# The GpSimd bias and residual schedule over the node groups in finish_attention

A Trainium2 kernel in raw Bass, reviewed for correctness before it was run.

## The reference

~~~python
import numpy as np
import jax
import jax.numpy as jnp
def _softmax(x, axis=-1):
    return jax.nn.softmax(x, axis=axis)
def _gelu(x):
    return jax.nn.gelu(x, approximate=True)
def _silu(x):
    return jax.nn.silu(x)
def _sigmoid(x):
    return jax.nn.sigmoid(x)
def _layernorm(x, axis=-1, eps=1e-05):
    m = jnp.mean(x, axis=axis, keepdims=True)
    v = jnp.var(x, axis=axis, keepdims=True)
    return (x - m) / jnp.sqrt(v + eps)
def _scatter_add(tgt, idx, src, axis=0):
    return tgt.at[idx].add(src)
def _segment_sum(src, seg, n):
    return jax.ops.segment_sum(src, seg, n)
kernel_name = 'mk_gnn_preln_d2_gnn_r8_91cdb6'
def setup_inputs(seed: int=0):
    np.random.seed(seed)
    _w = jnp.asarray
    def _rec_inputs():
        import jax
        import jax.numpy as jnp
        _gk = jax.random.key(seed)
        x = -0.000202 + 1 * jax.random.normal(jax.random.fold_in(_gk, 1), (6250, 128), jnp.float32)
        _s = jax.random.randint(jax.random.fold_in(_gk, 2), (100000,), 0, 6250, jnp.int32)
        _d = jax.random.randint(jax.random.fold_in(_gk, 3), (100000,), 0, 6250, jnp.int32)
        _loop = jnp.arange(6250, dtype=jnp.int32)
        src = jnp.concatenate([_s, _d, _loop])
        dst = jnp.concatenate([_d, _s, _loop])
        _o = jnp.argsort(dst, stable=True)
        src = src[_o]
        dst = dst[_o]
        edge_attr_50 = jax.random.uniform(jax.random.fold_in(_gk, 11), (206250, 50), jnp.float32, 0.0, 1)
        edge_type_3 = jax.random.randint(jax.random.fold_in(_gk, 13), (206250,), 0, 3, jnp.int32)
        node_type_3 = jax.random.randint(jax.random.fold_in(_gk, 14), (6250,), 0, 3, jnp.int32)
        return (x, src, dst, edge_attr_50, edge_type_3, node_type_3)
    x, src, dst, edge_attr_50, edge_type_3, node_type_3 = _rec_inputs()
    def _L0_gnn_setup():
        import jax, jax.numpy as jnp
        import numpy as np
        N = 6250
        E = 100000
        IN_C = 128
        OUT_C = 128
        N_TYPES = 3
        NEG_SLOPE = 0.2
        key = jax.random.key(seed)
        ks = jax.random.split(key, 10)
        x = jax.random.normal(ks[0], (N, IN_C), dtype=jnp.float32)
        edge_index = jax.random.randint(ks[1], (2, E), 0, N, dtype=jnp.int32)
        edge_type = jax.random.randint(ks[2], (E,), 0, N_TYPES, dtype=jnp.int32)
        node_type = jax.random.randint(ks[3], (N,), 0, 3, dtype=jnp.int32)
        s = 1.0 / np.sqrt(IN_C)
        emb_table = jax.random.normal(ks[4], (3, IN_C), dtype=jnp.float32)
        W = jax.random.normal(ks[5], (N_TYPES, IN_C, OUT_C), dtype=jnp.float32) * s
        att_src = jax.random.normal(ks[6], (N_TYPES, OUT_C), dtype=jnp.float32) * s
        att_dst = jax.random.normal(ks[7], (N_TYPES, OUT_C), dtype=jnp.float32) * s
        bias = jax.random.normal(ks[8], (N_TYPES, OUT_C), dtype=jnp.float32) * 0.01
        return {'x': x, 'edge_index': edge_index, 'edge_type': edge_type, 'node_type': node_type, 'emb_table': emb_table, 'W': W, 'att_src': att_src, 'att_dst': att_dst, 'bias': bias}
    _L0_gnn_all = _L0_gnn_setup()
    _L0_gnn_in = {k: v for k, v in _L0_gnn_all.items() if k in ('emb_table', 'W', 'att_src', 'att_dst', 'bias')}
    del _L0_gnn_all
    def _L1_gnn_setup():
        import jax, jax.numpy as jnp
        import numpy as np
        N_NODES = 6250
        N_EDGES = 200000
        HIDDEN = 128
        N_RBF = 50
        def _linear_init(key, fan_in, fan_out):
            kw, kb = jax.random.split(key)
            bound = 1.0 / np.sqrt(fan_in)
            W = jax.random.uniform(kw, (fan_in, fan_out), minval=-bound, maxval=bound, dtype=jnp.float32)
            b = jax.random.uniform(kb, (fan_out,), minval=-bound, maxval=bound, dtype=jnp.float32)
            return (W, b)
        key = jax.random.key(seed)
        ks = jax.random.split(key, 9)
        x = jax.random.normal(ks[0], (N_NODES, HIDDEN), dtype=jnp.float32)
        edge_index = jax.random.randint(ks[1], (2, N_EDGES), 0, N_NODES, dtype=jnp.int32)
        edge_attr = jax.random.uniform(ks[2], (N_EDGES, N_RBF), dtype=jnp.float32)
        fW1, fb1 = _linear_init(ks[3], N_RBF, HIDDEN)
        fW2, fb2 = _linear_init(ks[4], HIDDEN, HIDDEN)
        dW, db = _linear_init(ks[5], HIDDEN, HIDDEN)
        uW1, ub1 = _linear_init(ks[6], HIDDEN, HIDDEN)
        uW2, ub2 = _linear_init(ks[7], HIDDEN, HIDDEN)
        return {'x': x, 'edge_index': edge_index, 'edge_attr': edge_attr, 'fW1': fW1, 'fb1': fb1, 'fW2': fW2, 'fb2': fb2, 'dW': dW, 'db': db, 'uW1': uW1, 'ub1': ub1, 'uW2': uW2, 'ub2': ub2}
    _L1_gnn_all = _L1_gnn_setup()
    _L1_gnn_in = {k: v for k, v in _L1_gnn_all.items() if k in ('fW1', 'fb1', 'fW2', 'fb2', 'dW', 'db', 'uW1', 'ub1', 'uW2', 'ub2')}
    del _L1_gnn_all
    return {'x': x, 'src': src, 'dst': dst, 'edge_attr_50': edge_attr_50, 'edge_type_3': edge_type_3, 'node_type_3': node_type_3, 'L0_gnn_emb_table': _L0_gnn_in['emb_table'], 'L0_gnn_W': _L0_gnn_in['W'], 'L0_gnn_att_src': _L0_gnn_in['att_src'], 'L0_gnn_att_dst': _L0_gnn_in['att_dst'], 'L0_gnn_bias': _L0_gnn_in['bias'], 'L1_gnn_fW1': _L1_gnn_in['fW1'], 'L1_gnn_fb1': _L1_gnn_in['fb1'], 'L1_gnn_fW2': _L1_gnn_in['fW2'], 'L1_gnn_fb2': _L1_gnn_in['fb2'], 'L1_gnn_dW': _L1_gnn_in['dW'], 'L1_gnn_db': _L1_gnn_in['db'], 'L1_gnn_uW1': _L1_gnn_in['uW1'], 'L1_gnn_ub1': _L1_gnn_in['ub1'], 'L1_gnn_uW2': _L1_gnn_in['uW2'], 'L1_gnn_ub2': _L1_gnn_in['ub2']}
def reference(x, src, dst, edge_attr_50, edge_type_3, node_type_3, L0_gnn_emb_table, L0_gnn_W, L0_gnn_att_src, L0_gnn_att_dst, L0_gnn_bias, L1_gnn_fW1, L1_gnn_fb1, L1_gnn_fW2, L1_gnn_fb2, L1_gnn_dW, L1_gnn_db, L1_gnn_uW1, L1_gnn_ub1, L1_gnn_uW2, L1_gnn_ub2):
    import jax
    import jax.numpy as jnp
    def _L0_gnn_ref(x, edge_index, edge_type, node_type, emb_table, W, att_src, att_dst, bias):
        import jax, jax.numpy as jnp
        import numpy as np
        N = 6250
        E = 100000
        IN_C = 128
        OUT_C = 128
        N_TYPES = 3
        NEG_SLOPE = 0.2
        n = x.shape[0]
        x = x + emb_table[node_type]
        src, dst = (edge_index[0], edge_index[1])
        out_sum = jnp.zeros((n, OUT_C), dtype=x.dtype)
        for t in range(N_TYPES):
            xw = x @ W[t]
            a_s = xw @ att_src[t]
            a_d = xw @ att_dst[t]
            mask = edge_type == t
            e_raw = jax.nn.leaky_relu(a_s[src] + a_d[dst], NEG_SLOPE)
            e_self = jax.nn.leaky_relu(a_s + a_d, NEG_SLOPE)
            e_masked = jnp.where(mask, e_raw, -jnp.inf)
            m = jnp.maximum(jax.ops.segment_max(e_masked, dst, num_segments=n), e_self)
            m = jax.lax.stop_gradient(m)
            w_edge = jnp.where(mask, jnp.exp(e_raw - m[dst]), 0.0)
            w_self = jnp.exp(e_self - m)
            denom = jax.ops.segment_sum(w_edge, dst, num_segments=n) + w_self
            num = jax.ops.segment_sum(w_edge[:, None] * xw[src], dst, num_segments=n) + w_self[:, None] * xw
            out_sum = out_sum + num / denom[:, None] + bias[t]
        return out_sum
    def _L1_gnn_ref(x, edge_index, edge_attr, fW1, fb1, fW2, fb2, dW, db, uW1, ub1, uW2, ub2):
        import jax, jax.numpy as jnp
        import numpy as np
        N_NODES = 6250
        N_EDGES = 200000
        HIDDEN = 128
        N_RBF = 50
        def _linear_init(key, fan_in, fan_out):
            kw, kb = jax.random.split(key)
            bound = 1.0 / np.sqrt(fan_in)
            W = jax.random.uniform(kw, (fan_in, fan_out), minval=-bound, maxval=bound, dtype=jnp.float32)
            b = jax.random.uniform(kb, (fan_out,), minval=-bound, maxval=bound, dtype=jnp.float32)
            return (W, b)
        src, dst = (edge_index[0], edge_index[1])
        filters = jax.nn.silu(edge_attr @ fW1 + fb1) @ fW2 + fb2
        messages = (x[src] @ dW + db) * filters
        aggregated = jax.ops.segment_sum(messages, dst, num_segments=x.shape[0])
        upd = jax.nn.silu(aggregated @ uW1 + ub1) @ uW2 + ub2
        return x + upd
    edge_index = jnp.stack([src, dst])
    h = jnp.maximum(_layernorm(x, axis=-1), 0.0)
    x = x + _L0_gnn_ref(h, edge_index, edge_type_3, node_type_3, L0_gnn_emb_table, L0_gnn_W, L0_gnn_att_src, L0_gnn_att_dst, L0_gnn_bias)
    h = jnp.maximum(_layernorm(x, axis=-1), 0.0)
    x = x + _L1_gnn_ref(h, edge_index, edge_attr_50, L1_gnn_fW1, L1_gnn_fb1, L1_gnn_fW2, L1_gnn_fb2, L1_gnn_dW, L1_gnn_db, L1_gnn_uW1, L1_gnn_ub1, L1_gnn_uW2, L1_gnn_ub2)
    return x
_drawn_inputs = setup_inputs
def setup_inputs(seed=0):
    import zlib
    import numpy as np
    out = dict(_drawn_inputs(seed))
    spreads = {}
    factors = {'edge_attr_50': 5.857,
     'L0_gnn_bias': 5.754,
     'L1_gnn_db': 5.845,
     'L1_gnn_ub1': 8.0,
     'L1_gnn_ub2': 3.478}
    for name, (base, spread) in spreads.items():
        noise = np.random.default_rng([zlib.crc32(name.encode()), seed]).standard_normal(out[name].shape)
        drawn = base * np.exp(spread * noise) if base else spread * noise
        out[name] = jnp.asarray(drawn.astype(out[name].dtype))
    for name, factor in factors.items():
        out[name] = (out[name] * factor).astype(out[name].dtype)
    return out
~~~

## The kernel before

This version deadlocked:

~~~text
DeadlockException: Deadlock detected!
simulate(): machine quiescent with 31 timeline(s) still parked — deadlock:
  core 0 I-3702: parked on SemWait { wait: SyncWait { sync_type: semaphore, id: 210, ant_name: Some("fa_hdc"), wait_mode: sem_ge_imm, wait_value: Some(5), wait_reg: None }, receive_overhead_ns: 0 }
  core 0 I-3741: parked on SemWait { wait: SyncWait { sync_type: semaphore, id: 205, ant_name: Some("fa_relu"), wait_mode: sem_ge_imm, wait_value: Some(12), wait_reg: None }, receive_overhead_ns: 35 }
  core 0 I-4025: parked on DeviceAcquire { device: Engine { engine: PE, component: WAIT_STAGE }, role: OTHER, parts: DeviceParts { mask: 65535, mode: 0 } }
  core 0 I-4025: parked on SemWait { wait: SyncWait { sync_type: semaphore, id: 199, ant_name: Some("fa_part"), wait_mode: sem_ge_imm, wait_value: Some(131), wait_reg: None }, receive_overhead_ns: 29 }
  core 0 I-4026: parked on DeviceAcquire { device: Engine { engine: PE, component: WAIT_STAGE }, role: OTHER, parts: DeviceParts { mask: 65535, mode: 0 } }
  core 0 I-4027: parked on DeviceAcquire { device: Engine { engine: PE, component: WAIT_STAGE }, role: OTHER, parts: DeviceParts { mask: 65535, mode: 0 } }
  core 0 I-4029: parked on DeviceAcquire { device: Engine { engine: PE, component: WAIT_STAGE }, role: OTHER, parts: DeviceParts { mask: 65535, mode: 0 } }
  core 0 I-4030: parked on DeviceAcquire { device: Engine { engine: PE, component: WAIT_STAGE }, role: OTHER, parts: DeviceParts { mask: 65535, mode: 0 } }
[cut]
~~~

Parts that the change does not touch are left out, as marked.

~~~python
import numpy as np
import concourse.bass as bass
from concourse import mybir
from contextlib import ExitStack
N, D, NT, RBF = 6250, 128, 3, 50
E = 206250
P = 128
CH = 6
UE = CH * P
SL = 6
NU = -(-E // (UE * SL)) * SL
TURNS = NU // SL
UNITS = -(-E // UE)
REST = UNITS - (TURNS - 1) * SL
REST_CH = -(-(E - (UNITS - 1) * UE) // P)
EP = NU * UE
W = 32
KEYS = NT * W
G = 7
TILES = -(-N // P)
GROUPS = TILES // G
GN = G * P
NP = TILES * P
NW = NP + W
PASSES = NP // W
ROW = D + 1 + NT
TQ = NU // 3
SLOPE = 0.2
EPS = 1e-5
STEP = 2.0 ** 50
assert TILES % G == 0 and TQ <= P and GN // 2 <= 512
fp32, bf16 = mybir.dt.float32, mybir.dt.bfloat16
i32, u16 = mybir.dt.int32, mybir.dt.uint16
ALU, ACT, AX = mybir.AluOpType, mybir.ActivationFunctionType, mybir.AxisListType
# ... lines 35 to 37 left out
class Held:
    def __init__(self, nc, ctx):
        sb = lambda name, shape, dt=fp32: ctx.enter_context(nc.sbuf_tensor(name, shape, dt))
# ... lines 41 to 76 left out
def prepare(nc, h, a, acc, state, typ, table, project):
    with ExitStack() as ctx:
        sb = lambda name, shape, dt=fp32: ctx.enter_context(nc.sbuf_tensor("pr_" + name, shape, dt))
        pb = lambda name, n=1024: ctx.enter_context(nc.psum_tensor("pr_" + name, [P, n], fp32))
        sem = lambda name: ctx.enter_context(nc.semaphore("pr_" + name))
# ... lines 82 to 297 left out
STEPS = 8
# ... lines 299 to 337 left out
def chunks_of(i, s):
    return REST_CH if isinstance(i, int) and i == TURNS - 1 and s == REST - 1 else CH
def landed_by(r, i, s):
    if s >= REST:
# ... lines 342 to 344 left out
LOAD = 3
LOADS = SL // LOAD
# ... lines 347 to 383 left out
XS = 6
assert XS == SL
def attention_edges(nc, h, a, acc, state, typ, table, project):
    with ExitStack() as ctx:
        sb = lambda name, shape, dt=fp32: ctx.enter_context(nc.sbuf_tensor("ae_" + name, shape, dt))
        pb = lambda name, n=512: ctx.enter_context(nc.psum_tensor("ae_" + name, [P, n], fp32))
        sem = lambda name: ctx.enter_context(nc.semaphore("ae_" + name))
# ... lines 391 to 408 left out
        HALF = CH // 2 * KEYS
# ... lines 410 to 440 left out
        def _(act):
# ... lines 442 to 448 left out
            with act.Fori(0, pass_count(act, h)) as r:
# ... lines 450 to 475 left out
                def turn(i, first, count):
                    for s in range(count):
                        n = r * UNITS + i * SL + s + 1
                        lag1, lag2, lag3 = (not (first and s < k) for k in (1, 2, 3))
                        if lag1:
                            uppers(n - 1)
                        elsewhere(s, i * SL + s)
                        if lag3:
                            copy_sums(n - 3, first and s == 3)
                        if lag2:
                            exps(n - 2, s - 2)
                        raw(n, s, first and s == 0)
                        if lag2:
                            rescales(s - 2)
# ... lines 490 to 505 left out
        def _(pe):
# ... lines 507 to 517 left out
            with pe.Fori(0, pass_count(pe, h)) as r:
# ... lines 519 to 548 left out
                def turn(i, first, count):
                    base = bases(nc, mybir.EngineType.PE, h, i * SL, count)
                    for s in range(count):
                        n = r * UNITS + i * SL + s + 1
                        lag1, lag2, lag3 = (not (first and s < k) for k in (1, 2, 3))
                        if lag2:
                            highest_row(n - 2)
                        if lag3:
                            sums(n - 3, s - 3, range(0, CH // 2), first and s == 3)
                        if lag2:
                            maxima(n - 2, s - 2)
                        targets(n, base[s], first and s == 0)
                        if lag3:
                            sums(n - 3, s - 3, range(CH // 2, CH), False)
                            back(n - 3, first and s == 3)
                        if lag1:
                            turned(n - 1)
# ... lines 566 to 570 left out
                highest_row(n - 1)
                sums(n - 2, slot(UNITS - 3), range(CH), False)
                maxima(n - 1, before)
                turned(n)
                back(n - 2, False)
                highest_row(n)
                sums(n - 1, before, range(CH), False)
                maxima(n, last)
                back(n - 1, False)
                sums(n, last, range(REST_CH), False, REST_CH)
                back(n, False)
            pe.wait_ge(project.loaded, 48)
            pe.wait_ge(merged, 1)
            for j in range(RING):
                project.tile(nc, acc, j)
        @block.vector
        def _(dve):
            nc.vector.memset(rise[:, :, :], 0.0).then_inc(rise_zero, 1)
            with dve.Fori(0, pass_count(dve, h)) as r:
                def types(unit):
                    of = typ[:, bass.ds(unit, 1), :].rearrange("p o c -> p (o c)")
                    nc.vector.tensor_tensor(oh3[:, :, :], of.unsqueeze(2).to_broadcast([P, CH, NT]),
                                            h.iota[:, 0:NT].unsqueeze(1).to_broadcast([P, CH, NT]), ALU.is_equal).then_inc(s_oh, 1)
                def score(n, s, i):
                    dve.wait_ge(gathered[s], landed_by(r, i, s))
                    dve.wait_ge(s_oh, n)
                    nc.vector.tensor_tensor(pick[:, :, :], oh3[:, :, :], xg[:, s % XS, :, D + 1:ROW], ALU.mult).then_inc(s_pick, 1)
                    dve.wait_ge(s_pick, n)
                    nc.vector.tensor_reduce(out=sc[:, s % 2, :], in_=pick[:, :, :], op=ALU.add, axis=AX.X).then_inc(s_score, 1)
                def mask(n, s):
                    dve.wait_ge(s_raw, n)
                    nc.vector.scalar_tensor_tensor(out=scores, in0=off[:, s % 2, :, :].rearrange("p (h c) k -> p h (c k)", h=2), scalar=-1.0,
                                                   in1=scores, op0=ALU.mult, op1=ALU.add).then_inc(s_masked, 1)
                def leaky(n, s):
                    dve.wait_ge(s_upper, n)
                    nc.vector.scalar_tensor_tensor(out=by_half[s % 3], in0=scores, scalar=SLOPE, in1=upper[:, :].rearrange("p (h k) -> p h k", h=2),
                                                   op0=ALU.mult, op1=ALU.add).then_inc(s_leaky, 1)
                def highest(n, s):
                    dve.wait_ge(s_leaky, n)
                    nc.vector.tensor_reduce(out=high[:, :], in_=by_chunk[s % 3].rearrange("p c k -> p k c"), op=ALU.max, axis=AX.X).then_inc(s_high, 1)
                def highest_key(n):
                    dve.wait_ge(s_turned, n)
                    nc.vector.tensor_reduce(out=high_k[:, :], in_=ps_tz[0:KEYS, 0:P], op=ALU.max, axis=AX.X).then_inc(s_highk, 1)
                def raise_max(n, base):
                    m = state[32:33, :, bass.ds(base, W)]
                    new, fall = rise[32:33, 0, :], rise[32:33, 1, :]
                    dve.wait_ge(s_z, n)
                    nc.vector.tensor_tensor(kv(new), kv(ps_z[32:33, 0:KEYS]), m, ALU.max).then_inc(s_new, 1)
                    dve.wait_ge(s_new, n)
                    nc.vector.tensor_tensor(kv(fall), kv(new), m, ALU.subtract).then_inc(s_rise, 1)
                    dve.wait_ge(s_rise, n)
                    nc.vector.tensor_tensor(m, m, kv(new), ALU.max)
                def subtract(n, s):
                    dve.wait_ge(s_less, n)
                    nc.vector.tensor_tensor(by_chunk[s % 3], by_chunk[s % 3], less_max[s % 2].unsqueeze(1).to_broadcast([P, CH, KEYS]),
                                            ALU.add).then_inc(s_sub, 1)
                def scale(n, s, base, fresh, final):
                    win = bass.ds(base, W)
                    dve.wait_ge(s_rescale, n)
                    if not fresh:
                        dve.wait_ge(s_den, n - 1)
                    nc.vector.tensor_tensor(acc[:, :, win], acc[:, :, win], kv(rescale[s % 2]), ALU.mult)
                    last = nc.vector.tensor_tensor(state[64:65, :, win], state[64:65, :, win], kv(rescale[s % 2][64:65, :]), ALU.mult)
                    if final:
                        last.then_inc(s_scaled, 1)
                def add_sums(n, base, final):
                    win = bass.ds(base, W)
                    if final:
                        dve.wait_ge(s_scaled, 2 * r + final)
                    dve.wait_ge(s_back, n)
                    nc.vector.tensor_tensor(acc[:, :, win], acc[:, :, win], kv(ps_a[:, 0:KEYS]), ALU.add)
                    nc.vector.tensor_tensor(state[64:65, :, win], state[64:65, :, win], kv(ps_a[64:65, KEYS:2 * KEYS]), ALU.add).then_inc(s_den, 1)
                def step(n, s, i, unit, base, stages, fresh, late=0):
                    look, chain, weigh, rescaled, merge = (k in stages for k in range(5))
                    if weigh:
                        highest_key(n - 2)
                    if look:
                        types(unit)
                        score(n, s, i)
                    if weigh:
                        raise_max(n - 2, base(2))
                    if chain:
                        mask(n - 1, s - 1)
                    if merge:
                        add_sums(n - 4, base(4), max(late - 2, 0))
                    if rescaled:
                        scale(n - 3, s - 3, base(3), fresh and s == 3, late > 1)
                    if chain:
                        leaky(n - 1, s - 1)
                    if weigh:
                        subtract(n - 2, s - 2)
                    if chain:
                        highest(n - 1, s - 1)
                def turn(i, first, count):
                    back = 0 if first else 4
                    base = bases(nc, mybir.EngineType.DVE, h, i * SL - back, count - 2 + back)
                    for s in range(count):
                        step(r * UNITS + i * SL + s + 1, s, i, i * SL + s, lambda k: base[s + back - k],
                             [k for k in range(5) if not first or k <= s], first)
                start_pass(nc, dve, h, r, steps, key_ready, begun, rel, typ, less_key[:, :, :])
                with dve.If(r < 1), dve.Fori(0, GROUPS) as g:
                    dve.wait_ge(row_out, NT * g + 2 * NT)
                    own = state[32:33, :, bass.ds(g * GN, GN)]
                    nc.vector.scalar_tensor_tensor(out=own, in0=own, scalar=SLOPE, in1=own, op0=ALU.mult, op1=ALU.max).then_inc(row_max, 1)
                turns(dve, turn)
                base = bases(nc, mybir.EngineType.DVE, h, UNITS - 4, 4)
                for q in range(4):
                    step((r + 1) * UNITS + q + 1, slot(UNITS) + q, None, None, lambda k: base[q + 4 - k], range(q + 1, 5), False, q + 1)
                dve.wait_ge(s_den, (r + 1) * UNITS)
            dve.sem_inc(merged, 1)
            dve.wait_ge(project.loaded, 48)
            for t in range(1, NT):
                nc.vector.tensor_tensor(project.bias[:, 0, :], project.bias[:, 0, :], project.bias[:, t, :], ALU.add).then_inc(project.summed, 1)
                dve.wait_ge(project.summed, t)
RING = 4
class Project:
    def __init__(self, nc, ctx):
        sb = lambda name, shape: ctx.enter_context(nc.sbuf_tensor("pj_" + name, shape, fp32))
        self.w, self.dw, self.bias = sb("w", [P, NT, D]), sb("dw", [P, D]), sb("bias", [P, NT, D])
        self.den = sb("den", [TILES, NT, P])
        self.loaded, self.summed, self.first_in, self.tiles = (
            ctx.enter_context(nc.semaphore("pj_" + k)) for k in "loaded summed first_in tiles".split())
    def load(self, sp, a):
        sp.dma_start(self.w[:, :, :], a["L0_gnn_W"].rearrange("t i o -> i t o")).then_inc(self.loaded, 16)
        sp.dma_start(self.dw[:, :], a["L1_gnn_dW"][:, :]).then_inc(self.loaded, 16)
        sp.dma_start(self.bias[:, :, :], a["L0_gnn_bias"].rearrange("(o t) f -> o t f", o=1).to_broadcast([P, NT, D])).then_inc(self.loaded, 16)
    def part(self, j, t):
        at = j % RING * 512 + t * P
        return self.ring[:, at:at + P]
    def tile(self, nc, acc, j):
        for t in range(NT):
            last = nc.tensor.matmul(self.part(j, t), acc[:, t, j * P:(j + 1) * P], self.w[:, t, :], start=True, stop=True)
        last.then_inc(self.tiles, 1)
class Sources:
    def __init__(self, nc, ctx):
        self.idx = [ctx.enter_context(nc.sbuf_tensor(f"ce_idx{v}", [P, LOAD * CH], i32)) for v in range(LOADS)]
        self.idx_in = [ctx.enter_context(nc.semaphore(f"ce_idx_in{v}")) for v in range(LOADS)]
HALVES = ((0, 4), (4, G))
RUNS = ((0, 1), (2, 3), (4, 5, 6))
def part_counts():
    order = [(g * G + k, t) for g in range(GROUPS) for run in RUNS for t in range(NT) for k in run]
    return {part: n + 1 for n, part in enumerate(order)}
def finish_attention(nc, h, a, acc, table, y, project, sources):
    with ExitStack() as ctx:
        sb = lambda name, shape, dt=fp32: ctx.enter_context(nc.sbuf_tensor("fa_" + name, shape, dt))
        pb = lambda name: ctx.enter_context(nc.psum_tensor("fa_" + name, [P, 1024], fp32))
        sem = lambda name: ctx.enter_context(nc.semaphore("fa_" + name))
        r, db = sb("r", [P, NT, TILES]), sb("db", [P, D])
        x, relu, hd = sb("x", [P, 3, G, D]), sb("relu", [P, 2, G, D]), sb("hd", [P, 2, G, D])
        stats, moments = sb("stats", [P, G, 6]), sb("moments", [P, G, 2])
        dev, inv, shift, eps = sb("dev", [P, G]), sb("inv", [P, G]), sb("shift", [P, G]), sb("eps", [P, 1])
        ht = sb("ht", [P, GN])
        ps_h, ps_m = pb("ps_h"), pb("ps_m")
        ps_den = ps_m[:, 0:NT * TILES].rearrange("p (t j) -> p t j", t=NT)
        x_in, stored = ([sem(f"{k}{s}") for s in range(n)] for k, n in (("x_in", 3), ("stored", 2)))
        (s_den, s_inverted, db_in, epsilon, s_xb, s_part, s_stats, s_var,
         s_dev, s_inv, s_shift, s_relu, s_y, s_turned, s_ht, s_hd, s_hdc) = (sem(k) for k in (
             "den inverted db_in eps xb part stats var dev inv shift relu y turned ht hd hdc").split())
        parts = part_counts()
        block = ctx.enter_context(nc.Block())
        def rows(g):
            return x[:, g % 3, :, :] if g else h.first_x
        @block.sync
        def _(sp):
            def load_x(g):
                if g > 3:
                    sp.wait_ge(s_y, g - 2)
                sp.dma_start(x[:, g % 3, :, :], a["x"][g, :, :, :]).then_inc(x_in[g % 3], 16)
            def store(g):
                sp.wait_ge(s_hdc, g + 1)
                sp.dma_start(table[g * GN:(g + 1) * GN, :].rearrange("(t p) r -> p t r", p=P), hd[:, g % 2, :, :]).then_inc(stored[g % 2], 16)
            load_x(1)
            load_x(2)
            sp.dma_start(db[:, :], a["L1_gnn_db"].rearrange("(o f) -> o f", o=1).to_broadcast([P, D])).then_inc(db_in, 16)
            load_x(3)
            first_indices(sp, a, sources.idx, sources.idx_in)
            for g in range(GROUPS):
                store(g)
                if g + 4 < GROUPS:
                    load_x(g + 4)
            for s in range(2):
                sp.wait_ge(stored[s], 16 * ((GROUPS + 1 - s) // 2))
        @block.gpsimd
        def _(pool):
            def add_bias(g):
                if g:
                    pool.wait_ge(x_in[g % 3], 16 * ((g - 1) // 3) + 16)
                else:
                    pool.wait_ge(project.first_in, 16)
                for a0, a1 in HALVES:
                    nc.gpsimd.tensor_tensor(rows(g)[:, a0:a1, :], rows(g)[:, a0:a1, :],
                                            project.bias[:, 0, :].unsqueeze(1).to_broadcast([P, a1 - a0, D]), ALU.add).then_inc(s_xb, 1)
            def add_relu(g):
                pool.wait_ge(s_relu, 2 * g + 2)
                nc.gpsimd.tensor_tensor(y[:, g, :, :], rows(g), relu[:, g % 2, :, :], ALU.add).then_inc(s_y, 1)
            pool.wait_ge(project.summed, NT - 1)
            for g in range(4):
                add_bias(g)
            for g in range(GROUPS - 1):
                add_relu(g)
                if g + 4 < GROUPS and g:
                    add_bias(g + 3)
            pool.wait_ge(s_y, GROUPS - 1)
        @block.tensor
        def _(pe):
            def projected(j):
                if j >= RING:
                    pe.wait_ge(s_part, parts[j - RING, NT - 1])
                project.tile(nc, acc, j)
            def turn(g, k):
                a0, a1 = HALVES[k]
                pe.wait_ge(s_relu, 2 * g + k + 1)
                if g:
                    pe.wait_ge(s_ht, 2 * g - 1 + k)
                for j in range(a0, a1):
                    last = nc.tensor.transpose(ps_h[:, j * P:(j + 1) * P], relu[:, g % 2, j, :], h.ident)
                last.then_inc(s_turned, 1)
            def messages(g):
                for k, (a0, a1) in enumerate(HALVES):
                    pe.wait_ge(s_ht, 2 * g + k + 1)
                    if g:
                        pe.wait_ge(s_hdc, g)
                    else:
                        pe.wait_ge(s_inverted, 2)
                    for j in range(a0, a1):
                        last = nc.tensor.matmul(ps_m[:, j * P:(j + 1) * P], ht[:, j * P:(j + 1) * P], project.dw[:, :], start=True, stop=True)
                    last.then_inc(s_hd, 1)
            for t in range(NT):
                last = nc.tensor.transpose(ps_den[:, t, :], project.den[:, t, :], h.ident[0:TILES, 0:TILES])
            last.then_inc(s_den, 1)
            for j in range(RING, G):
                projected(j)
            for g in range(GROUPS):
                more = range((g + 1) * G, min(g + 2, GROUPS) * G)
                for j in more[:-1]:
                    projected(j)
                turn(g, 0)
                for j in more[-1:]:
                    projected(j)
                turn(g, 1)
                messages(g)
        @block.scalar
        def _(act):
            act.wait_ge(epsilon, 1)
            for g in range(GROUPS):
                act.wait_ge(s_var, g + 1)
                nc.scalar.activation(dev[:, :], moments[:, :, 1], ACT.Sqrt, bias=eps[:, :]).then_inc(s_dev, 1)
                act.wait_ge(s_shift, g + 1)
                if g > 1:
                    act.wait_ge(s_y, g - 1)
                for a0, a1 in HALVES:
                    for j in range(a0, a1):
                        last = nc.scalar.activation(relu[:, g % 2, j, :], rows(g)[:, j, :], ACT.Relu, bias=shift[:, j:j + 1], scale=inv[:, j:j + 1])
                    last.then_inc(s_relu, 1)
                for k, (a0, a1) in enumerate(HALVES):
                    act.wait_ge(s_turned, 2 * g + k + 1)
                    if g:
                        act.wait_ge(s_hd, 2 * g - 1 + k)
                    nc.scalar.copy(ht[:, a0 * P:a1 * P], ps_h[:, a0 * P:a1 * P]).then_inc(s_ht, 1)
        @block.vector
        def _(dve):
            def combine(g, run):
                for t in range(NT):
                    for k in run:
                        j = g * G + k
                        if t == 0:
                            dve.wait_ge(project.tiles, j + 1)
                            dve.wait_ge(s_xb, 2 * g + (1 if k < HALVES[0][1] else 2))
                        else:
                            dve.wait_ge(s_part, parts[j, t - 1])
                        nc.vector.scalar_tensor_tensor(out=rows(g)[:, k, :], in0=project.part(j, t), scalar=r[:, t, j:j + 1], in1=rows(g)[:, k, :],
                                                       op0=ALU.mult, op1=ALU.add).then_inc(s_part, 1)
            def store_messages(g):
                dve.wait_ge(s_hd, 2 * g + 2)
                if g > 1:
                    dve.wait_ge(stored[g % 2], 16 * (g // 2))
                nc.vector.tensor_tensor(hd[:, g % 2, :, :], ps_m[:, 0:GN].rearrange("p (t f) -> p t f", t=G),
                                        db[:, :].unsqueeze(1).to_broadcast([P, G, D]), ALU.add).then_inc(s_hdc, 1)
            def group(g):
                for run in RUNS:
                    for k in run:
                        dve.wait_ge(s_part, parts[g * G + k, NT - 1])
                        last = nc.vector.bn_stats(stats[:, k, :], rows(g)[:, k, :])
                last.then_inc(s_stats, 1)
                dve.wait_ge(s_stats, g + 1)
                for j in range(G):
                    last = nc.vector.bn_aggr(moments[:, j, :], stats[:, j, :])
                last.then_inc(s_var, 1)
                if g == 0:
                    nc.vector.reciprocal(r[:, :, G:TILES], ps_den[:, :, G:TILES]).then_inc(s_inverted, 1)
                    dve.wait_ge(db_in, 16)
                    dve.wait_ge(s_inverted, 2)
                if g + 1 < GROUPS:
                    combine(g + 1, RUNS[0])
                dve.wait_ge(s_dev, g + 1)
                nc.vector.reciprocal(inv[:, :], dev[:, :]).then_inc(s_inv, 1)
                dve.wait_ge(s_inv, g + 1)
                nc.vector.scalar_tensor_tensor(out=shift[:, :], in0=moments[:, :, 0], scalar=-1.0, in1=inv[:, :],
                                               op0=ALU.mult, op1=ALU.mult).then_inc(s_shift, 1)
                if g:
                    store_messages(g - 1)
                if g + 1 < GROUPS:
                    for run in RUNS[1:]:
                        combine(g + 1, run)
            nc.vector.memset(eps[:, :], EPS).then_inc(epsilon, 1)
            dve.wait_ge(s_den, 1)
            nc.vector.reciprocal(r[:, :, 0:G], ps_den[:, :, 0:G]).then_inc(s_inverted, 1)
            dve.wait_ge(s_inverted, 1)
            for run in RUNS:
                combine(0, run)
            for g in range(GROUPS):
                group(g)
            g = GROUPS - 1
            dve.wait_ge(s_relu, 2 * g + 2)
            nc.vector.tensor_tensor(y[:, g, :, :], rows(g), relu[:, g % 2, :, :], ALU.add).then_inc(s_y, 1)
            store_messages(g)
            dve.wait_ge(s_y, GROUPS)
def convolution_edges(nc, h, a, acc, update, table, sources):
    with ExitStack() as ctx:
        sb = lambda name, shape, dt=fp32: ctx.enter_context(nc.sbuf_tensor("ce_" + name, shape, dt))
        pb = lambda name, n=1024: ctx.enter_context(nc.psum_tensor("ce_" + name, [P, n], fp32))
        sem = lambda name: ctx.enter_context(nc.semaphore("ce_" + name))
        H = UE // 2
        fw1, fb1, fw2, fb2 = sb("fw1", [RBF, D]), sb("fb1", [D, 1]), sb("fw2", [D, D]), sb("fb2", [P, D])
        xg = sb("xg", [P, XS, CH, D])
        ea = sb("ea", [RBF, LOADS, LOAD * UE])
        hid = sb("hid", [P, 2, UE])
        msg = sb("msg", [P, 3, CH, D])
        hot = sb("hot", [P, 3, CH, W])
        rel = h.plan
        ps_h = pb("ps_h")
        ps_f = [pb(f"ps_f{b}") for b in range(2)]
        ps_a = [pb(f"ps_a{b}", 512) for b in range(2)]
        sem_landed = sem("landed")
        gathered = [sem(f"gathered{s}") for s in range(XS)]
        ea_in = [sem(f"ea_in{v}") for v in range(LOADS)]
        (w_in, pool_turn, steps, key_ready, begun, cleared, s_hid, s_act, s_flt, s_bias, s_msg, s_sum, s_acc) = (
            sem("c_" + k) for k in "w_in pool_turn steps key_ready begun cleared hid act flt bias msg sum acc".split())
        block = ctx.enter_context(nc.Block())
        @block.sync
        def _(sp):
            sp.dma_start(fw1[:, :], a["L1_gnn_fW1"][:, :]).then_inc(w_in, 16)
            sp.dma_start(fb1[:, :], a["L1_gnn_fb1"].rearrange("(f o) -> f o", o=1)).then_inc(w_in, 16)
            sp.dma_start(fw2[:, :], a["L1_gnn_fW2"][:, :]).then_inc(w_in, 16)
            sp.dma_start(fb2[:, :], a["L1_gnn_fb2"].rearrange("(o f) -> o f", o=1).to_broadcast([P, D])).then_inc(w_in, 16)
            update.load(sp, a)
            def attributes(r, i, v):
                sp.wait_ge(s_hid, r * UNITS + (XS if isinstance(i, int) and i == 0 else (i - 1) * SL + LOAD * (v + 1) + XS))
                sp.dma_start(ea[:, v, :],
                             a["edge_attr_50"][:, 0:10, bass.ds((i * LOADS + v) * LOAD * UE, LOAD * UE)]).then_inc(ea_in[v], 16)
            load_indices(sp, a, h, sources.idx, sources.idx_in, gathered, sem_landed, attributes)
        @block.scalar
        def _(act):
            act.wait_ge(w_in, 64)
            with act.Fori(0, pass_count(act, h)) as r:
                def turn(i, first, count):
                    for s in range(count):
                        n, b = r * UNITS + i * SL + s + 1, s % 2
                        act.wait_ge(s_hid, n + XS)
                        if not (first and s < 2):
                            act.wait_ge(s_flt, n - 2)
                        nc.scalar.activation(hid[:, b, :].rearrange("p (k e) -> p k e", k=2), ps_h[:, :].rearrange("p (k e) -> p k e", k=2)[:, :, 0:H],
                                             ACT.Silu, bias=fb1[:, :]).then_inc(s_act, 1)
                turns(act, turn)
        @block.gpsimd
        def _(pool):
            gather_units(pool, h, table, xg, D, sources.idx, sources.idx_in, gathered, s_msg, pool_turn)
        @block.tensor
        def _(pe):
            pe.sem_inc(s_hid, XS)
            pe.wait_ge(w_in, 64)
            with pe.Fori(0, pass_count(pe, h)) as r:
                def filters(n, s, fresh):
                    b = s % 2
                    pe.wait_ge(s_act, n)
                    if not fresh:
                        pe.wait_ge(s_msg, n - 2 + XS)
                    for c in range(CH):
                        last = nc.tensor.matmul(ps_f[b][:, c * D:(c + 1) * D], hid[:, b, c * P:(c + 1) * P], fw2[:, :], start=True, stop=True)
                    last.then_inc(s_flt, 1)
                def sums(n, s, fresh, count=CH):
                    if not fresh:
                        pe.wait_ge(s_acc, n - 2)
                    pe.wait_ge(s_msg, n + XS)
                    for c in range(count):
                        last = nc.tensor.matmul(ps_a[s % 2][:, 0:W], msg[:, s % 3, c, :], hot[:, s % 3, c, :], start=(c == 0), stop=(c == count - 1))
                    last.then_inc(s_sum, 1)
                def turn(i, first, count):
                    for s in range(count):
                        n = r * UNITS + i * SL + s + 1
                        if not (first and s < 1):
                            pe.wait_ge(s_act, n - 1)
                        if s % LOAD == 0:
                            pe.wait_ge(ea_in[s // LOAD], 16 * (r * TURNS + i + 1))
                        for k in range(2):
                            q = (2 * (s % LOAD) + k) * H
                            last = nc.tensor.matmul(ps_h[:, k * 512:k * 512 + H], fw1[:, :], ea[:, s // LOAD, q:q + H], start=True, stop=True)
                        last.then_inc(s_hid, 1)
                        if not (first and s < 1):
                            filters(n - 1, (s - 1) % SL, first and s < 3)
                        if not (first and s < 3):
                            sums(n - 3, (s - 3) % SL, first and s < 5)
                turns(pe, turn)
                n = (r + 1) * UNITS
# ... lines 975 to 979 left out
        def _(dve):
# ... lines 981 to 985 left out
            with dve.Fori(0, pass_count(dve, h)) as r:
# ... lines 987 to 1003 left out
                def turn(i, first, count):
                    back = 0 if first else 4
                    base = bases(nc, mybir.EngineType.DVE, h, i * SL - back, count - 4 + back)
                    for s in range(count):
                        n, v = r * UNITS + i * SL + s + 1, (s - 1) % SL
                        if not (first and s < 4):
                            merge(n - 4, (s - 4) % SL, base[s + back - 4], first and s == 4)
                        if not (first and s < 1):
                            one_hot(i * SL + s - 1, v)
                            messages(n - 1, v, i if s else i - 1)
# ... lines 1014 to 1023 left out
class Update:
    def __init__(self, nc, ctx):
        sb = lambda name, shape: ctx.enter_context(nc.sbuf_tensor("up_" + name, shape, fp32))
        self.w1, self.b1, self.w2, self.b2 = sb("w1", [D, D]), sb("b1", [D, 1]), sb("w2", [D, D]), sb("b2", [P, D])
        self.loaded = ctx.enter_context(nc.semaphore("up_loaded"))
# ... lines 1029 to 1033 left out
def finish(nc, h, acc, update, y, out):
    with ExitStack() as ctx:
        sb = lambda name, shape, dt=fp32: ctx.enter_context(nc.sbuf_tensor("fi_" + name, shape, dt))
        pb = lambda name: ctx.enter_context(nc.psum_tensor("fi_" + name, [P, 1024], fp32))
        sem = lambda name: ctx.enter_context(nc.semaphore("fi_" + name))
# ... lines 1039 to 1106 left out
def program(nc, a, out):
    table0 = nc.dram_tensor("table0", (NP, ROW), fp32).ap()
    table1 = nc.dram_tensor("table1", (NP, D), fp32).ap()
    with ExitStack() as ctx:
        h = Held(nc, ctx)
        sums = ctx.enter_context(nc.sbuf_tensor("sums", [P, NT, NW], fp32))
        project, sources = Project(nc, ctx), Sources(nc, ctx)
        with ExitStack() as banks:
            with nc.sbuf_tensor("state", [P, NT, NW], fp32) as state, nc.sbuf_tensor("typ", [P, NU, CH], bf16) as typ:
                prepare(nc, h, a, sums, state, typ, table0, project)
                project.ring = banks.enter_context(nc.psum_tensor("ring", [P, 512 * RING], fp32))
                attention_edges(nc, h, a, sums, state, typ, table0, project)
            y = ctx.enter_context(nc.sbuf_tensor("y", [P, GROUPS, G, D], fp32))
# ... lines 1120 to 1124 left out
def kernel(**inputs):
# ... lines 1126 to 1148 left out
    a = {k[3:]: nc.dram_tensor(k, v.shape, mybir.dt.from_np(v.dtype), kind="ExternalInput").ap() for k, v in arrays.items()}
    out = nc.dram_tensor("out_x", (NP, D), fp32, kind="ExternalOutput").ap()
# ... lines 1151 to 1154 left out
~~~

## The change

The GpSimd engine adds the summed attention bias to each group of seven node tiles before VectorE combines the projections into it. Later it adds the ReLU output to form `y`. Groups 0 to 3 have their own buffers and get their bias up front; each later group gets it once the group three places earlier has been consumed and its slot reloaded. The new bound `0 < g < GROUPS - 3` issues the bias add for groups 4, 5 and 6 inside the residual loop.

~~~diff
--- before.py
+++ after.py
@@ -767,9 +767,9 @@
             for g in range(4):
                 add_bias(g)
             for g in range(GROUPS - 1):
                 add_relu(g)
-                if g + 4 < GROUPS and g:
+                if 0 < g < GROUPS - 3:
                     add_bias(g + 3)
             pool.wait_ge(s_y, GROUPS - 1)
         @block.tensor
         def _(pe):
~~~

## The check

The check is the build for the chip, then a run in the instruction-level simulator with its race detector on. The run must end, and the outputs must be finite and agree with the reference within bounds. The ways it can end:

A. it passes
B. a data race: two accesses to the same memory (SBUF, PSUM or DRAM) that nothing orders, a PSUM bank conflict among them
C. a semaphore race: a wait that different increments can meet, or an increment or clear that is not ordered with a wait and can change what the wait sees
D. deadlock or hang: instructions wait on each other for ever, whether the build finds the cycle, the simulator stops, or the run times out
E. NaN or inf turns up in an output or on the way
F. wrong values: finite, but they differ from the reference by more than the check allows
G. a read of memory that was never written or still holds another tile's data, or an access out of bounds
H. the build refuses the kernel: no space, an operand or instruction that the hardware rules do not allow, or a check of the builder such as low-precision accumulation
I. the chip stops the program with an error

## The review, before the run

The constants are `TILES` = 49, `G` = 7 and `GROUPS` = 7, so the pool loop runs g = 0..5. The old test `g + 4 < GROUPS and g` held for g = 1 and 2 and issued `add_bias(4)` and `add_bias(5)` only. The new test holds for g = 1, 2, 3 and issues groups 4, 5 and 6.

**The reported deadlock.** PE is parked on `fa_part` >= 131. With 21 parts per group, that is `parts[42, 2]`, in the first run of group 6. DVE reaches it only after `dve.wait_ge(s_xb, 2 * g + ...)` = 13. The old pool gave 2 × 6 = 12 increments; the new one gives 14. The other parked waits, `fa_relu` 12 (`add_relu(5)`) and `fa_hdc` 5 (`store(4)`), follow from that stall.

**x slots.** Group 0 is in `h.first_x`; groups 1 to 6 are in slots 1, 2, 0, 1, 2, 0. `load_x(6)` overwrites group 3's slot after `sp.wait_ge(s_y, g - 2)` = 4, which is `add_relu(3)`. That add waited for `s_relu` 8, hence for `shift` and for the `bn_stats` of group 3. `add_bias(6)` waits for `x_in[0]` >= 16·(5//3)+16 = 32, and groups 3 and 6 supply 32.

**New cycles.** Pool order is bias 0–3, relu 0, relu 1, bias 4, relu 2, bias 5, relu 3, bias 6, relu 4, relu 5.
- Bias 6 needs `load_x(6)`, which SP issues after `store(2)`. That needs `s_hdc` 3, from `store_messages(2)` in DVE `group(3)`.
- `group(3)` needs bias 4 for `combine(4, ...)`, and bias 4 needs only `s_hdc` 1 and `s_y` 2.
- Bias 6 is first needed in `group(5)`. Nothing runs backwards.
- ACT group 6 waits for `s_y` 5, which is relu 4 after bias 6; neither needs ACT group 6.

**Tail, not reached before.**
- PE at g = 5 projects tiles 42..48. At g = 6 `more` is empty and both slices are harmless.
- `store_messages(5)` waits for `stored[1]` 32, from groups 1 and 3. `store_messages(6)` waits for `stored[0]` 48, from groups 0, 2 and 4.
- SP ends on 64 and 48, from four and three stores.
- `relu[:, 0]` is rewritten for group 6 after `s_y` 5 (relu 4). ACT had already waited for PE's transposes of group 4.

**PSUM.** `HALVES` cuts 896 columns at 512, a bank boundary. Transposes wait on `s_ht`. `messages` waits for `s_hdc` g, or for `s_inverted` 2 in group 0, where `ps_den` shares the bank. All are unchanged.

**Pool operands.** The Trainium skill's "GPSIMD Engine Reference" says that Pool has no access to PSUM and that each core serves its own 16 partitions. Both pool adds use SBUF only and keep partitions in place.

**Least trusted place.** `s_y` has two producers. Pool increments it six times; DVE adds a seventh after `dve.wait_ge(s_relu, 2 * g + 2)` = 14. ACT group 6 waited only for `s_y` 5, so `add_relu(5)` and DVE's add are unordered. `pool.wait_ge(s_y, GROUPS - 1)` = 6 could therefore be met by five pool increments plus DVE's one.

No data hangs on it. DVE ends on `dve.wait_ge(s_y, GROUPS)` = 7, which needs every increment, so `y` is complete once DVE finishes the block. All other waits on `s_y` are for at most 5 and precede DVE's increment through ACT or through `load_x(6)`. In time, relu 5 should finish well before ACT's group 6. A strict detector could still name this wait. That line predates the change, and the old run stopped before reaching it.

**Other phases.** The old run got through `prepare` and `attention_edges`. `convolution_edges` and `finish` are not changed by this edit, but the old run shows nothing about them, and parts are not visible. Numerics are untouched except that group 6 now gets its bias once, as the reference requires.

Chances: A 0.66, B 0.05, C 0.16, D 0.04, E 0.01, F 0.05, G 0.01, H 0.01, I 0.01.

Forecast: A

## The result

The version failed with a semaphore race.

~~~text
SemaphoreRace: DVE (I-4752) increments semaphore 206:fa_y from 6 to 7 and is not ordered after Pool (I-4758)'s wait for it >= 6, which can be met by Pool (I-3744) (incremented it to 6) and also by this update: on hardware the wait may pass after either.
~~~

## The repair

A later version passed the same check. Against the failing version:

~~~diff
--- before.py
+++ after.py
@@ -764,19 +764,18 @@
                 pool.wait_ge(s_relu, 2 * g + 2)
                 nc.gpsimd.tensor_tensor(y[:, g, :, :], rows(g), relu[:, g % 2, :, :], ALU.add).then_inc(s_y, 1)
             pool.wait_ge(project.summed, NT - 1)
             for g in range(4):
                 add_bias(g)
             for g in range(GROUPS - 1):
                 add_relu(g)
                 if 0 < g < GROUPS - 3:
                     add_bias(g + 3)
-            pool.wait_ge(s_y, GROUPS - 1)
         @block.tensor
         def _(pe):
             def projected(j):
                 if j >= RING:
                     pe.wait_ge(s_part, parts[j - RING, NT - 1])
                 project.tile(nc, acc, j)
             def turn(g, k):
                 a0, a1 = HALVES[k]
                 pe.wait_ge(s_relu, 2 * g + k + 1)
@@ -876,21 +875,20 @@
             dve.wait_ge(s_den, 1)
             nc.vector.reciprocal(r[:, :, 0:G], ps_den[:, :, 0:G]).then_inc(s_inverted, 1)
             dve.wait_ge(s_inverted, 1)
             for run in RUNS:
                 combine(0, run)
             for g in range(GROUPS):
                 group(g)
             g = GROUPS - 1
             dve.wait_ge(s_relu, 2 * g + 2)
-            nc.vector.tensor_tensor(y[:, g, :, :], rows(g), relu[:, g % 2, :, :], ALU.add).then_inc(s_y, 1)
+            nc.vector.tensor_tensor(y[:, g, :, :], rows(g), relu[:, g % 2, :, :], ALU.add)
             store_messages(g)
-            dve.wait_ge(s_y, GROUPS)
 def convolution_edges(nc, h, a, acc, update, table, sources):
     with ExitStack() as ctx:
         sb = lambda name, shape, dt=fp32: ctx.enter_context(nc.sbuf_tensor("ce_" + name, shape, dt))
         pb = lambda name, n=1024: ctx.enter_context(nc.psum_tensor("ce_" + name, [P, n], fp32))
         sem = lambda name: ctx.enter_context(nc.semaphore("ce_" + name))
         H = UE // 2
         fw1, fb1, fw2, fb2 = sb("fw1", [RBF, D]), sb("fb1", [D, 1]), sb("fw2", [D, D]), sb("fb2", [P, D])
         xg = sb("xg", [P, XS, CH, D])
         ea = sb("ea", [RBF, LOADS, LOAD * UE])
~~~

## Which parts matter

Each of these was run through the same check:

- only the part of the repair at lines 773 to 773 (from `pool.wait_ge(s_y, GROUPS - 1)`) of the failing version: passed the check
- only the part of the repair at lines 885 to 887 (from `nc.vector.tensor_tensor(y[:, g, :, :], rows(g), relu[:, g % 2, :, :], `) of the failing version: passed the check

## Why

`s_y` is one semaphore with two producers. Pool raises it once per `add_relu(g)` for g = 0..5, six times in all. DVE raises it a seventh time in its tail, on the `y[:, g, :, :]` add for g = 6. Two end waits use it: `pool.wait_ge(s_y, GROUPS - 1)`, which asks for 6, and `dve.wait_ge(s_y, GROUPS)`, which asks for 7.

What holds DVE's seventh increment back is `dve.wait_ge(s_relu, 2 * g + 2)`, with value 14, plus DVE's own earlier work. ACT raises `s_relu` to 14 in its group 6. Before that group's Relu it waits on `act.wait_ge(s_y, g - 1)`, with value 5. So DVE's increment is ordered after five Pool increments, the fifth being `add_relu(4)`.

Nothing orders it against the sixth, `add_relu(5)`, whose own wait is for `s_relu` 12. Nothing orders it after Pool's wait for 6 either.

The simulated run reached 6 through Pool and then 7 through DVE. The opposite order is equally allowed: five Pool increments plus DVE's one also make 6, and Pool's wait then passes while `add_relu(5)` is unfinished. That is the tool's message: the wait "can be met by Pool (I-3744) (incremented it to 6) and also by this update".

The change to the loop bound did not create this. The earlier version stopped with a wait for `fa_relu` 12 still parked, the value `add_relu(5)` needs, so it never came to Pool's end wait. The new bound `0 < g < GROUPS - 3` adds `add_bias(6)`, which brings `s_xb` to 14 instead of 12. DVE can then combine group 6, and the run reaches the old tail. That the run saw `fa_y` go from 6 to 7 shows it got past the earlier stall.

The repair has two parts, and each alone passed the check.

- Removing only `pool.wait_ge(s_y, GROUPS - 1)` takes away the one ambiguous wait. DVE's wait for 7 stays and is unambiguous, because it needs all seven increments. The waits for 5 or less, in ACT and in `load_x`, all come before DVE's increment through the chains that feed it.
- Removing only DVE's `.then_inc(s_y, 1)` and `dve.wait_ge(s_y, GROUPS)` leaves Pool as the sole producer. Its wait for 6 can then be met only by its own sixth increment. The wait for 7 had to go with the increment, since six increments could never reach it.

Either part is a real cure of the semaphore fault: afterwards no wait on `s_y` can pass on the wrong increment. Doing both is more than the check requires.

With both parts applied, no printed wait in this block covers the completion of `add_relu(5)`. DVE's last write to `y` carries no increment of its own; the next DVE increment behind it is the one in `store_messages(6)`, which SP's last store waits for. The full repair still passed, race detector on, so something orders those writes before `y` is read. The printed code does not show whether that is the end of the block or a later phase.

## On a chip

The wait could truly pass early on a chip, since the code orders neither increment before the other, and Pool would then leave its list with `add_relu(5)` unfinished. Harm to `y` looks unlikely from the code: DVE still waits for 7, and the repair without Pool's wait passed. Whether Pool leaving early could touch reused buffers depends on how the block ends, which nothing shown settles.

## The review in hindsight

The review found the fault and forecast another letter. Its "Least trusted place" paragraph names both producers, the missing order between `add_relu(5)` and DVE's add, and the way five Pool increments plus DVE's one reach 6. That is the substance of the tool's message, yet C got 0.16.

The step that went wrong is the weight given to "No data hangs on it." Nothing shown contradicts that sentence, but it answers the question of a data race. The check lists separately "a wait that different increments can meet", and the review had just shown that this held. DVE's wait for 7 needs every increment but does not make Pool's wait for 6 unambiguous.

"In time, relu 5 should finish well before ACT's group 6" adds expected timing, which is not an order. "That line predates the change, and the old run stopped before reaching it" is true, but it argues for suspicion: the line had not been tested by that run, and this change was what let the run reach it.

The counts that cleared the earlier deadlock, the slots and the tail waits hold up: the run got past the stall and both partial repairs passed.

## What to carry to other kernels

When a semaphore has two producers, take each wait below the total count and ask which sets of increments can reach it. If more than one set can, the wait is a semaphore race even when no data depends on it. A later wait for the full count, or the likely timing, does not close that question. After a deadlock fix, check the code behind the old stall as if it were new, because the earlier run never tested it.
